# A change to a kernel

A Trainium2 kernel in raw Bass. Each change is traced through the code before it is run; then its result is given, and at the end why.

## The inputs

From the reference program:

~~~python
kernel_name = 'mk_early_fusion_d1_tok_img768_r4_1a9aac'
~~~

The reference program's inputs, by name, type and shape:

~~~text
x: float32 [2, 3, 64, 64]
txt: float32 [2, 128, 192]
L0_tok_W0: float32 [64, 48]
L0_tok_b0: float32 [64]
L0_tok_W1: float32 [64, 192]
L0_tok_b1: float32 [64]
L0_tok_W2: float32 [64, 768]
L0_tok_b2: float32 [64]
L0_tok_Wf: float32 [192, 192]
L0_tok_bf: float32 [192]
L0_tok_idx0: int32 [4096]
L0_tok_idx1: int32 [1024]
L0_tok_idx2: int32 [256]
L0_attn_w_qkv: float32 [192, 576]
L0_attn_b_qkv: float32 [576]
L0_attn_w_out: float32 [192, 192]
L0_attn_b_out: float32 [192]
L0_ffn_w_router: float32 [4, 192]
L0_ffn_gamma1: float32 [192]
L0_ffn_beta1: float32 [192]
L0_ffn_w1: float32 [1344, 192]
L0_ffn_b1: float32 [1344]
L0_ffn_w2: float32 [384, 960]
L0_ffn_b2: float32 [384]
~~~

## The kernel

This version passes the check below. Parts that the changes do not touch are left out, as marked.

~~~python
from contextlib import ExitStack
import numpy as np
import concourse.bass as bass
from concourse import mybir
F32 = mybir.dt.float32
F32R = mybir.dt.float32r
BF16 = mybir.dt.bfloat16
U32 = mybir.dt.uint32
ALU = mybir.AluOpType
ACT = mybir.ActivationFunctionType
AX_X = mybir.AxisListType.X
P = 128
B = 2
IMG = 64
CH = 3
GP = 16
EMBED = 64
D = 192
D2 = D - P
IMG_TOK = 256
TXT_TOK = 128
SEQ = IMG_TOK + TXT_TOK
TOK = B * SEQ
NT = TOK // P
TB = SEQ // P
H = 12
HD = D // H
SLOT = 64
PAIRS = H // 2
HEADS = B * H
GROUP = 3
GROUPS = HEADS // GROUP
AHEAD = 6
VW = HD + 1
MLP = 4 * D
MT = MLP // P
E = 4
CAP = SEQ // 2
BLOCKS = [0, 24, 48, 96, 192]
KC = MT + 2
def constants():
    def interp(n_in):
        pos = np.clip((np.arange(IMG_TOK) + 0.5) * (n_in / IMG_TOK) - 0.5, 0, n_in - 1)
        i0 = np.floor(pos).astype(int)
        i1 = np.minimum(i0 + 1, n_in - 1)
        w = pos - i0
        a = np.zeros((B, n_in, B, IMG_TOK), np.float32)
        for b in range(B):
            a[b, i0, b, np.arange(IMG_TOK)] += (1.0 - w).astype(np.float32)
            a[b, i1, b, np.arange(IMG_TOK)] += w.astype(np.float32)
        return a.reshape(B * n_in, B * IMG_TOK)
    wide = np.zeros((P, P + 512 + 16), np.float32)
    wide[:, :P] = np.eye(P)
    wide[:, P:P + 512] = interp(64)
    wide[:, P + 512 + 7] = 1.0
    small = np.zeros((32, 512 + E * P + B * (D + 1)), np.float32)
    small[:, :512] = interp(16)
    for e in range(E):
        small[[e, E + e, 2 * E + e], 512 + e * P:512 + (e + 1) * P] = 1.0
    for b in range(B):
        at = 512 + E * P + b * (D + 1)
        for e in range(E):
            small[b * E + e, at:at + BLOCKS[e + 1]] = 1.0
            small[b * E + e, at + D] = 1.0
    return wide, small
def ring_uses():
    uses = []
    for step in range(-AHEAD, HEADS + 1):
        head = step + AHEAD
        if head < HEADS:
            uses += [("S", head, qt) for qt in range(TB)]
        if 0 < head <= HEADS and head % GROUP == 0:
            uses.append(("M", head // GROUP - 1))
    return uses
def early_fusion(nc, rows0, rows1, rows2, idx0, idx1, idx2, w0, w1, w2, tok_bias, wf, bf, txt,
                 wqkv, wout, wr, gb, fc1, fc2, wide, small, out):
    uses = ring_uses()
    use_at = {u: n for n, u in enumerate(uses)}
    with ExitStack() as ctx:
        def sb(name, shape, dt=F32):
            return ctx.enter_context(nc.sbuf_tensor(name, shape, dt))
        def sem(name):
            return ctx.enter_context(nc.semaphore(name))
        psum = ctx.enter_context(nc.psum_tensor("psum", [P, 8, 512], F32))
        wide_sb = sb("wide_sb", [P, P + 512 + 16])
        small_sb = sb("small_sb", [32, 512 + E * P + B * (D + 1)])
        eye = wide_sb[:, 0:P]
        interp1 = wide_sb[:, P:P + 512]
        interp2 = small_sb[:, 0:512]
        eye_bf = sb("eye_bf", [P, P], BF16)
        pick_col = sb("pick_col", [P, 15], BF16)
        spread = sb("spread", [3 * E, E, P], BF16)
        masks = small_sb[0:B * E, 512 + E * P:].rearrange("p (b d) -> p b d", b=B)
        ix0 = sb("ix0", [P, 32], U32)
        ix1 = sb("ix1", [P, 8], U32)
        ix2 = sb("ix2", [P, 2], U32)
# ... lines 97 to 102 left out
        wqkv_a = sb("wqkv_a", [P, 3 * D])
        wqkv_b = sb("wqkv_b", [D2 + 1, 3 * D])
# ... lines 105 to 107 left out
        wr_b = sb("wr_b", [D2, E])
        gb_a = sb("gb_a", [P, 2])
        gb_b = sb("gb_b", [D2, 2])
        fc1_a = sb("fc1_a", [P, MLP + 3 * D])
        fc1_b = sb("fc1_b", [D2 + 1, MLP + 3 * D])
        fc2_in = sb("fc2_in", [P, KC, 2 * D])
        fc2_sb = fc2_in[:, :, 0:D]
        gat0 = sb("gat0", [P, 32, 6])
        gat1 = sb("gat1", [P, 8, 24])
        gat2 = sb("gat2", [P, 2, 96])
# ... lines 118 to 122 left out
        turned2 = sb("turned2", [96, 8, B, 16])
        level1 = sb("level1", [P, EMBED])
        level2 = sb("level2", [32, EMBED])
        levels = sb("levels", [EMBED, 3, 512])
        hid = sb("hid", [P, NT, D])
        xn = sb("xn", [P, NT, D])
        stats = sb("stats", [P, NT, 6])
# ... lines 130 to 132 left out
        half = sb("half", [P, NT])
# ... lines 134 to 136 left out
        nat_k = sb("nat_k", [P, 2, H, SLOT])
        q_t = sb("q_t", [P, PAIRS, TOK], F32R)
        k_t = sb("k_t", [P, PAIRS, TOK], F32R)
        v_sb = sb("v_sb", [P, NT, H, VW])
        neg_max = sb("neg_max", [P, 3, TB, GROUP])
        max_row = sb("max_row", [GROUP, 2, SEQ], F32R)
        prob = sb("prob", [P, 3, TB, SEQ])
        den = sb("den", [P, 2, GROUP * TB])
        att = sb("att", [P, NT, D])
        att_a = sb("att_a", [P, TOK])
        att_b = sb("att_b", [D2 + 1, TOK])
# ... lines 148 to 153 left out
        rest = sb("rest", [P, NT, 2, E])
        gate_rows = sb("gate_rows", [3 * E, NT, P], BF16)
        beats = sb("beats", [P, 4, SEQ], BF16)
        ones_row = sb("ones_row", [B * E, SEQ])
        rank = sb("rank", [B * E, SEQ])
        inside = sb("inside", [B * E, SEQ])
        last_rank = sb("last_rank", [B * E, 1])
        room = sb("room", [B * E, 1])
        at_edge = sb("at_edge", [B * E, SEQ])
        place = sb("place", [B * E, SEQ])
        chosen = sb("chosen", [B * E, SEQ])
        weight = sb("weight", [P, NT, E])
        weight_d = sb("weight_d", [P, NT, D])
        acc = sb("acc", [P, NT, D])
        gelu = sb("gelu", [P, MT, TOK])
        gate_all = gelu[:, 0:E, :].rearrange("p c (b n) -> p b c n", b=B)
        z = y0
        in_idx = sem("in_idx")
        in_tok = sem("in_tok")
        in_txt = sem("in_txt")
        in_qkv = sem("in_qkv")
        in_out = sem("in_out")
        in_fc1 = sem("in_fc1")
        in_fc2 = sem("in_fc2")
        got1 = sem("got1")
        got2 = sem("got2")
        got0 = sem("got0")
        consts_ready = sem("consts_ready")
        apart = sem("apart")
        pe_tok = sem("pe_tok")
        ev_tok = sem("ev_tok")
        ev_level = sem("ev_level")
        dve_done = sem("dve_done")
# ... lines 187 to 190 left out
        pe_turn = sem("pe_turn")
        turned = sem("turned")
        qkv_done = sem("qkv_done")
        high_ready = sem("high_ready")
        low_ready = sem("low_ready")
# ... lines 196 to 201 left out
        rows_in = [[sem(f"rows_in_{n}_{layer}") for n in range(GROUPS)] for layer in range(2)]
        s2_done = sem("s2_done")
        exp_ready = sem("exp_ready")
        av_done = sem("av_done")
        norm_ready = sem("norm_ready")
        proj_done = sem("proj_done")
        hid_ready = sem("hid_ready")
        logits_done = sem("logits_done")
# ... lines 210 to 229 left out
        def s1_count(layer, head, qt):
            return layer * HEADS * TB + head * TB + qt + 1
        @block.sync
        def _(sp):
            sp.dma_start(ix1[:], idx1).then_inc(in_idx, 16)
            sp.dma_start(ix2[:], idx2).then_inc(in_idx, 16)
            sp.dma_start(ix0[:], idx0).then_inc(in_idx, 16)
            for dst, src in ((wide_sb, wide), (small_sb, small), (w1_sb, w1), (w2_sb, w2), (w0_sb, w0),
                             (tok_bias_sb, tok_bias), (wf_sb, wf)):
                sp.dma_start(dst[:], src).then_inc(in_tok, 16)
            sp.dma_start(bf_sb[:], bf[0:1, :].to_broadcast([P, D])).then_inc(in_tok, 16)
            for b in range(B):
                sp.dma_start(hid[:, TB * b + TB - 1, :], txt[b]).then_inc(in_txt, 16)
            sp.dma_start(wqkv_a[:], wqkv[0:P]).then_inc(in_qkv, 16)
            sp.dma_start(wqkv_b[:], wqkv[P:]).then_inc(in_qkv, 16)
            sp.dma_start(wout_a[:], wout[0:P]).then_inc(in_out, 16)
            sp.dma_start(wout_b[:], wout[P:]).then_inc(in_out, 16)
            sp.dma_start(wr_a[:], wr[0:P]).then_inc(in_out, 16)
            sp.dma_start(wr_b[:], wr[P:]).then_inc(in_out, 16)
            sp.dma_start(gb_a[:], gb[0:P]).then_inc(in_out, 16)
            sp.dma_start(gb_b[:], gb[P:]).then_inc(in_out, 16)
            sp.dma_start(fc1_a[:], fc1[0:P]).then_inc(in_fc1, 16)
            sp.dma_start(fc1_b[:], fc1[P:]).then_inc(in_fc1, 16)
            sp.dma_start(fc2_in[:, 0:KC - 1, :], fc2[0:(KC - 1) * P].rearrange("(c p) d -> p c d", p=P)).then_inc(in_fc2, 16)
            sp.dma_start(fc2_in[0:D2 + 1, KC - 1, :], fc2[(KC - 1) * P:]).then_inc(in_fc2, 16)
            for layer in range(2):
                for g in range(GROUPS):
                    sp.wait_ge(rows_ready, layer * GROUPS + g + 1)
                    for n in range(GROUP):
                        b, h = divmod(g * GROUP + n, H)
                        at = SLOT * (h % 2) + 3 * HD
                        sp.dma_start(q_t[at:at + 1, h // 2, b * SEQ:(b + 1) * SEQ].bitcast(F32),
                                     max_row[n:n + 1, g % 2, :].bitcast(F32)).then_inc(rows_in[layer][g], 16)
            for t in range(NT):
                b, p = divmod(t, TB)
                sp.wait_ge(z_ready, t + 1)
                sp.dma_start(out[b, p * P:(p + 1) * P, :], z[:, t, :]).then_inc(stored, 16)
            sp.wait_ge(stored, 16 * NT)
        @block.gpsimd
        def _(pool):
            pool.wait_ge(in_idx, 48)
            def gather(dst, rows, index, done):
                nc.gpsimd.indirect_dma_start(
                    out=dst, out_offset=None, in_=rows,
                    in_offset=bass.IndirectOffsetOnAxis(ap=index, axis=0)).then_inc(done, 16)
            for j in range(8):
                gather(gat1[:, j, :], rows1, ix1[:, j:j + 1], got1)
            for j in range(2):
                gather(gat2[:, j, :], rows2, ix2[:, j:j + 1], got2)
            for j in range(32):
                gather(gat0[:, j, :], rows0, ix0[:, j:j + 1], got0)
            pool.wait_ge(consts_ready, 1)
            for n in range(3):
                pool.wait_ge(mv_ready, n + 1)
                pool.tensor_tensor(rstd[:], var_eps[:], half[:], ALU.pow).then_inc(rstd_ready, 1)
        @block.tensor
        def _(pe):
            mm = nc.tensor.matmul
            pe.wait_ge(in_tok, 128)
# ... lines 289 to 324 left out
            def turn(src, t, bank, done):
                nc.tensor.transpose(psum[:, bank, 0:P], src[:, t, 0:P], eye)
                nc.tensor.transpose(psum[0:D2, bank, P:2 * P], src[:, t, P:D], eye).then_inc(done, 1)
            def project(layer, weights, at):
                wa, wb = weights
                def stacks(t):
                    pe.wait_ge(high_ready, 2 * (layer * NT + t + 1))
                    pe.wait_ge(low_ready, layer * NT + t + 1)
                    for u in range(3):
                        n = 3 * (layer * NT + t) + u
                        if n >= 2:
                            pe.wait_ge(stack_ready, n - 1)
                        for i in range(4):
                            c = 4 * u + i
                            nat = (nat_q, nat_k)[c // PAIRS]
                            pair = c % PAIRS
                            last = nc.tensor.transpose(
                                psum[:, 6 + n % 2, i * P:(i + 1) * P],
                                nat[:, t % 2, 2 * pair:2 * pair + 2, :], eye)
                        last.then_inc(stack_psum, 1)
                for t in range(NT):
                    if layer == 0:
                        pe.wait_ge(xn_ready, t + 1)
                        if t >= 2:
                            pe.wait_ge(turned, t - 1)
                        turn(xn, t, 4 + t % 2, pe_turn)
                        pe.wait_ge(turned, t + 1)
                    else:
                        pe.wait_ge(hin_ready, t // TB + 1)
                    if t >= 2:
                        pe.wait_ge(high_ready, 2 * (layer * NT + t - 1))
                        pe.wait_ge(low_ready, layer * NT + t - 1)
                    tok = slice(t * P, (t + 1) * P)
                    for bank, w in ((2 * (t % 2), slice(at, at + 2 * D)),
                                    (2 * (t % 2) + 1, slice(at + 2 * D, at + 3 * D))):
                        n = w.stop - w.start
                        mm(psum[:, bank, 0:n], x_a[:, tok], wa[:, w], start=True, stop=False)
                        last = mm(psum[:, bank, 0:n], x_b[:, tok], wb[:, w], start=False, stop=True)
                    last.then_inc(qkv_done, 1)
                    if t >= 1:
                        stacks(t - 1)
                stacks(NT - 1)
            def attention(layer):
                def free_ring_bank(n):
                    if n < 2:
                        return
                    if uses[n - 2][0] == "S":
                        pe.wait_ge(max_ready, s1_count(layer, uses[n - 2][1], uses[n - 2][2]))
                    else:
                        pe.wait_ge(rows_ready, layer * GROUPS + uses[n - 2][1] + 1)
                def scores_for_max(head):
                    b, h = divmod(head, H)
                    rows = slice(SLOT * (h % 2), SLOT * (h % 2) + 3 * HD)
                    for qt in range(TB):
                        n = use_at[("S", head, qt)]
                        free_ring_bank(n)
                        mm(psum[:, n % 2, 0:SEQ], q_t[rows, h // 2, b * SEQ + qt * P:b * SEQ + (qt + 1) * P],
                           k_t[rows, h // 2, b * SEQ:(b + 1) * SEQ], start=True, stop=True).then_inc(s1_done, 1)
                def turn_maxima(g):
                    n = use_at[("M", g)]
                    free_ring_bank(n)
                    pe.wait_ge(max_ready, s1_count(layer, g * GROUP + GROUP - 1, TB - 1))
                    for qt in range(TB):
                        last = nc.tensor.transpose(psum[0:GROUP, n % 2, qt * P:(qt + 1) * P],
                                                   neg_max[:, g % 3, qt, :], eye)
                    last.then_inc(rows_psum, 1)
                def scores_for_exp(head):
                    b, h = divmod(head, H)
                    rows = slice(SLOT * (h % 2), SLOT * (h % 2) + 3 * HD + 1)
                    if head % GROUP == 0:
                        pe.wait_ge(rows_in[layer][head // GROUP], 16 * GROUP)
                    for kt in range(TB):
                        n = layer * HEADS * TB + head * TB + kt
                        if n >= 4:
                            pe.wait_ge(exp_ready, n - 3)
                        mm(psum[:, 2 + n % 4, 0:SEQ], k_t[rows, h // 2, b * SEQ + kt * P:b * SEQ + (kt + 1) * P],
                           q_t[rows, h // 2, b * SEQ:(b + 1) * SEQ], start=True, stop=True).then_inc(s2_done, 1)
                def weigh_values(head):
                    b, h = divmod(head, H)
                    g, hl = divmod(head, GROUP)
                    if hl == 0 and g >= 2:
                        pe.wait_ge(norm_ready, layer * GROUPS + g - 1)
                    pe.wait_ge(exp_ready, s1_count(layer, head, TB - 1))
                    for qt in range(TB):
                        at = (hl * TB + qt) * VW
                        for kt in range(TB):
                            last = mm(psum[:, 6 + g % 2, at:at + VW], prob[:, head % 3, kt, qt * P:(qt + 1) * P],
                                      v_sb[:, TB * b + kt, h, :], start=kt == 0, stop=kt == TB - 1)
                    last.then_inc(av_done, 1)
                pe.wait_ge(stack_ready, 3 * NT * (layer + 1))
                for step in range(-AHEAD, HEADS + 1):
                    if 0 <= step < HEADS:
                        scores_for_exp(step)
                    head = step + AHEAD
                    if head < HEADS:
                        scores_for_max(head)
                    if 0 < head <= HEADS and head % GROUP == 0:
                        turn_maxima(head // GROUP - 1)
                    if step >= 1:
                        weigh_values(step - 1)
            pe.wait_ge(in_qkv, 32)
            project(0, (wqkv_a, wqkv_b), 0)
            attention(0)
            pe.wait_ge(in_out, 96)
            for t in range(NT):
                pe.wait_ge(norm_ready, GROUPS // B * (t // TB + 1))
                if t >= 2:
                    pe.wait_ge(turned, NT + t - 1)
                turn(att, t, t % 2, pe_turn)
                pe.wait_ge(turned, NT + t + 1)
                if t >= 2:
                    pe.wait_ge(hid_ready, t - 1)
                tok = slice(t * P, (t + 1) * P)
                mm(psum[:, 2 + t % 2, 0:D], att_a[:, tok], wout_a[:], start=True, stop=False)
                mm(psum[:, 2 + t % 2, 0:D], att_b[:, tok], wout_b[:], start=False, stop=True).then_inc(proj_done, 1)
            for t in range(NT):
                pe.wait_ge(xn_ready, NT + t + 1)
# ... lines 442 to 482 left out
            last.then_inc(chosen_psum, 1)
            pe.wait_ge(in_fc1, 32)
            for n in range(B * MT):
                b, f = divmod(n, MT)
# ... lines 487 to 490 left out
                mm(psum[:, 4 + n % 2, 0:SEQ], fc1_a[:, f * P:(f + 1) * P], x_a[:, tok], start=True, stop=False)
                mm(psum[:, 4 + n % 2, 0:SEQ], fc1_b[:, f * P:(f + 1) * P], x_b[:, tok],
                   start=False, stop=True).then_inc(fc1_done, 1)
            project(1, (fc1_a, fc1_b), MLP)
            attention(1)
            for t in range(NT):
                pe.wait_ge(norm_ready, GROUPS + GROUPS // B * (t // TB + 1))
                if t >= 2:
                    pe.wait_ge(turned, 4 * NT + t - 1)
                turn(att, t, t % 2, pe_turn)
                if t == 0:
                    pe.wait_ge(gelu_ready, B * MT)
                if t >= 2:
                    pe.wait_ge(z_ready, t - 1)
# ... lines 505 to 509 left out
                mm(psum[:, 2 + t % 2, 0:D], att_b[:, tok], fc2_sb[0:D2 + 1, MT + 1, :],
                   start=False, stop=True).then_inc(fc2_done, 1)
        @block.scalar
        def _(act):
# ... lines 514 to 522 left out
            def copy_turned(n, bank, dst_a, dst_b):
                t = n % NT
                tok = slice(t * P, (t + 1) * P)
                act.wait_ge(pe_turn, n + 1)
                act.activation(dst_a[:, tok], psum[:, bank, 0:P], ACT.Copy)
                act.activation(dst_b[0:D2, tok], psum[0:D2, bank, P:2 * P], ACT.Copy).then_inc(turned, 1)
# ... lines 529 to 540 left out
            def project(layer):
                for t in range(NT):
                    if layer == 0:
                        copy_turned(t, 4 + t % 2, x_a, x_b)
                    act.wait_ge(qkv_done, layer * NT + t + 1)
                    if t == 0:
                        act.wait_ge(consts_ready, 1)
                    if layer * NT + t >= 2:
                        act.wait_ge(stack_psum, 3 * (layer * NT + t - 1))
                    src = psum[:, 2 * (t % 2), 0:2 * D].rearrange("p (s h d) -> p s h d", s=2, h=H)
                    for s, nat, slots in ((0, nat_q, (0, 2)), (1, nat_k, (0, 1))):
                        dst = nat[:, t % 2].bitcast(F32R)
                        for n, slot in enumerate(slots):
                            last = act.activation(dst[:, :, slot * HD:(slot + 1) * HD], src[:, s], ACT.Copy)
                        last.then_inc(high_ready, 1)
                    if t >= 1:
                        stacks(layer, t - 1)
                stacks(layer, NT - 1)
            def attention(layer):
                for step in range(-AHEAD, HEADS + 1):
                    if 0 <= step < HEADS:
                        for kt in range(TB):
                            n = layer * HEADS * TB + step * TB + kt
                            act.wait_ge(s2_done, n + 1)
                            if layer * HEADS + step >= 3:
                                act.wait_ge(av_done, layer * HEADS + step - 2)
                            act.activation(prob[:, step % 3, kt, :], psum[:, 2 + n % 4, 0:SEQ], ACT.Exp,
                                           scale=float(HD) ** -0.5).then_inc(exp_ready, 1)
                    head = step + AHEAD
                    if 0 < head <= HEADS and head % GROUP == 0:
                        g = head // GROUP - 1
                        act.wait_ge(rows_psum, layer * GROUPS + g + 1)
                        if g >= 2:
                            act.wait_ge(rows_in[layer][g - 2], 16 * GROUP)
                        elif layer:
                            act.wait_ge(rows_in[0][GROUPS - 2 + g], 16 * GROUP)
                        act.activation(max_row[:, g % 2, :], psum[0:GROUP, use_at[("M", g)] % 2, 0:SEQ],
                                       ACT.Copy).then_inc(rows_ready, 1)
            project(0)
            attention(0)
            for t in range(NT):
                copy_turned(NT + t, t % 2, att_a, att_b)
            for t in range(NT):
                copy_turned(2 * NT + t, 4 + t % 2, xf_a, xf_b)
            act.wait_ge(logits_in, 1)
            act.activation(gate[:], gate[:], ACT.Exp).then_inc(exp4_ready, 1)
            for t in range(NT):
                tok = slice(t * P, (t + 1) * P)
                act.wait_ge(pe_turn, 3 * NT + t + 1)
                act.activation(x_a[:, tok], psum[:, 4 + t % 2, 0:P], ACT.Identity, scale=gb_a[:, 0:1], bias=gb_a[:, 1:2])
                act.activation(x_b[0:D2, tok], psum[0:D2, 4 + t % 2, P:2 * P], ACT.Identity,
# ... lines 592 to 595 left out
            for b in range(B):
                for e in range(E):
                    n = b * E + e
                    act.wait_ge(spread_done, n + 1)
                    act.activation(gate_all[:, b, e, :], psum[:, n % 4, 0:SEQ], ACT.Copy).then_inc(gate_all_ready, 1)
            for n in range(B * MT):
                b, f = divmod(n, MT)
                act.wait_ge(fc1_done, n + 1)
                act.activation(gelu[:, f, b * SEQ:(b + 1) * SEQ], psum[:, 4 + n % 2, 0:SEQ], ACT.Gelu).then_inc(gelu_ready, 1)
            project(1)
            attention(1)
            for t in range(NT):
                copy_turned(4 * NT + t, t % 2, att_a, att_b)
        @block.vector
        def _(dve):
            chain = [0]
            def link(instruction):
                chain[0] += 1
                instruction.then_inc(dve_done, 1)
                dve.wait_ge(dve_done, chain[0])
            dve.memset(half[:], -0.5)
            dve.memset(x_b[D2:D2 + 1, :], 1.0)
            dve.memset(att_b[D2:D2 + 1, :], 1.0)
            dve.memset(v_sb[:], 1.0)
            dve.memset(ones_row[:], 1.0)
            dve.memset(nat_q[:], 0.0)
            dve.memset(nat_k[:], 1.0).then_inc(consts_ready, 1)
            dve.wait_ge(in_tok, 128)
# ... lines 624 to 634 left out
            dve.wait_ge(pe_tok, 3)
            dve.tensor_copy(level1[:], psum[:, 2, 0:EMBED]).then_inc(ev_tok, 1)
            dve.wait_ge(pe_tok, 4)
            dve.tensor_copy(level2[:], psum[0:32, 3, 0:EMBED]).then_inc(ev_tok, 1)
            dve.wait_ge(got0, 32 * 16)
            for gt in range(2):
                last = dve.tensor_copy(own0[:, gt], gat0[:, GP * gt:GP * (gt + 1), :].rearrange("p j (b c) -> p b j c", b=B))
            last.then_inc(apart, 1)
# ... lines 643 to 647 left out
            dve.wait_ge(in_txt, 32)
            def layer_norm(n, src, dst, eps, ready):
                for t in range(NT):
                    last = dve.bn_stats(stats[:, t, :], src[:, t, :])
                link(last)
                for t in range(NT):
                    last = dve.bn_aggr(mv[:, t, :], stats[:, t, :])
                link(last)
                dve.tensor_scalar(var_eps[:], mv[:, :, 1], eps, None, ALU.add).then_inc(mv_ready, 1)
                dve.wait_ge(rstd_ready, n + 1)
                for t in range(NT):
                    dve.tensor_scalar(dst[:, t, :], src[:, t, :], mv[:, t, 0:1], rstd[:, t:t + 1],
                                      ALU.subtract, ALU.mult).then_inc(ready, 1)
            def project(layer):
                for t in range(NT):
                    dve.wait_ge(high_ready, 2 * (layer * NT + t + 1))
                    bank = psum[:, 2 * (t % 2), 0:2 * D].rearrange("p (s h d) -> p s h d", s=2, h=H)
                    dve.tensor_tensor(nat_q[:, t % 2, :, HD:2 * HD].bitcast(F32R), bank[:, 0], nat_q[:, t % 2, :, 0:HD], ALU.subtract)
                    dve.tensor_tensor(nat_k[:, t % 2, :, 2 * HD:3 * HD].bitcast(F32R), bank[:, 1], nat_k[:, t % 2, :, 0:HD], ALU.subtract)
                    dve.tensor_copy(v_sb[:, t, :, 0:HD], psum[:, 2 * (t % 2) + 1, 0:D].rearrange("p (h d) -> p h d", h=H))\
                       .then_inc(low_ready, 1)
            def attention(layer):
                def normalise(g):
                    b, h0 = divmod(g * GROUP, H)
                    dve.wait_ge(av_done, layer * HEADS + (g + 1) * GROUP)
                    o = psum[:, 6 + g % 2, 0:GROUP * TB * VW].rearrange("p (n d) -> p n d", d=VW)
                    link(dve.reciprocal(den[:, g % 2, :], o[:, :, HD]))
                    dst = att[:, TB * b:TB * (b + 1), h0 * HD:(h0 + GROUP) * HD].rearrange("p q (h d) -> p h q d", h=GROUP)
                    dve.tensor_tensor(dst, o[:, :, 0:HD].rearrange("p (h q) d -> p h q d", h=GROUP),
                                      den[:, g % 2, :].rearrange("p (h q o) -> p h q o", h=GROUP, o=1).to_broadcast([P, GROUP, TB, HD]),
                                      ALU.mult).then_inc(norm_ready, 1)
                for step in range(-AHEAD, HEADS + 1):
                    head = step + AHEAD
                    if head < HEADS:
                        g, hl = divmod(head, GROUP)
                        for qt in range(TB):
                            dve.wait_ge(s1_done, s1_count(layer, head, qt))
                            if hl == 0 and qt == 0 and g >= 3:
                                dve.wait_ge(rows_psum, layer * GROUPS + g - 2)
                            dve.tensor_reduce(neg_max[:, g % 3, qt, hl:hl + 1], psum[:, use_at[("S", head, qt)] % 2, 0:SEQ],
                                              AX_X, ALU.max, negate=True).then_inc(max_ready, 1)
                    if step >= 1 and step % GROUP == 0:
                        normalise(step // GROUP - 1)
            layer_norm(0, hid, xn, 1e-5, xn_ready)
            project(0)
# ... lines 693 to 723 left out
                dve.tensor_scalar(beats[:, n % 4, :], gate_all[:, b, e, :], gate[:, TB * b + mt, e:e + 1], None,
                                  ALU.is_lt).then_inc(beats_ready, 1)
            dve.wait_ge(counted, B * E * TB)
            link(dve.tensor_copy(rank[:], psum[0:B * E, 6, 0:SEQ]))
            link(dve.tensor_scalar(inside[:], rank[:], float(CAP), None, ALU.is_lt))
            link(dve.tensor_tensor(place[:], rank[:], inside[:], ALU.mult))
            link(dve.tensor_reduce(last_rank[:], place[:], AX_X, ALU.max))
# ... lines 731 to 737 left out
            for b in range(B):
                tok = slice(b * SEQ, (b + 1) * SEQ)
                dve.wait_ge(coef_psum, b + 1)
                dve.tensor_tensor(x_a[:, tok], x_a[:, tok], psum[:, b, 0:SEQ], ALU.mult)
                dve.tensor_tensor(x_b[:, tok], x_b[:, tok], psum[0:D2 + 1, 2 + b, 0:SEQ], ALU.mult).then_inc(hin_ready, 1)
            dve.wait_ge(chosen_psum, 1)
            for b in range(B):
# ... lines 745 to 750 left out
                n = BLOCKS[e + 1] - BLOCKS[e]
                dve.tensor_copy(weight_d[:, :, BLOCKS[e]:BLOCKS[e + 1]],
                                weight[:, :, e:e + 1].to_broadcast([P, NT, n]))
            dve.wait_ge(in_fc2, 32)
            dve.tensor_tensor(fc2_sb[:, 0:KC - 1, :], fc2_in[:, 0:KC - 1, 0:D], fc2_in[:, 0:KC - 1, D:2 * D], ALU.add)
            link(dve.tensor_tensor(fc2_sb[0:D2 + 1, KC - 1, :], fc2_in[0:D2 + 1, KC - 1, 0:D],
                                   fc2_in[0:D2 + 1, KC - 1, D:2 * D], ALU.add))
            project(1)
            attention(1)
            for t in range(NT):
                dve.wait_ge(fc2_done, t + 1)
                link(dve.tensor_tensor(z[:, t, :], psum[:, 2 + t % 2, 0:D], weight_d[:, t, :], ALU.mult))
                dve.tensor_tensor(z[:, t, :], z[:, t, :], acc[:, t, :], ALU.add).then_inc(z_ready, 1)
def kernel(x, txt, L0_tok_W0, L0_tok_b0, L0_tok_W1, L0_tok_b1, L0_tok_W2, L0_tok_b2, L0_tok_Wf, L0_tok_bf,
           L0_tok_idx0, L0_tok_idx1, L0_tok_idx2, L0_attn_w_qkv, L0_attn_b_qkv, L0_attn_w_out, L0_attn_b_out,
# ... lines 766 to 770 left out
    def patches(p):
        h = IMG // p
        t = x.reshape(B, CH, h, p, h, p).transpose(2, 4, 0, 3, 5, 1)
        return t.reshape(h * h, B * p * p * CH)
    def index(name, shape, order):
        i = a[name].view(np.uint32)
        return i.reshape(shape).transpose(order)
    wide, small = constants()
# ... lines 779 to 801 left out
    args = [nc.dram_tensor(k, v.shape, mybir.dt.from_np(v.dtype), kind="ExternalInput").ap() for k, v in arrays.items()]
    out = nc.dram_tensor("out", (B, SEQ, D), F32, kind="ExternalOutput").ap()
# ... lines 804 to 807 left out
~~~

## The check

Each version is built for the chip and then run in the instruction-level simulator with its race detector on. The run must end, and the outputs must be finite and agree with the reference within bounds. A version can fail by a data race, a semaphore race, a deadlock, NaN or inf, wrong values, a read of memory that it has not written, or a refusal by the build. The simulator fills memory that was never written with NaN and refuses most reads of bytes that still belong to an earlier tile.

## Change 1, to the kernel above

~~~diff
--- before.py
+++ after.py
@@ -30,14 +30,18 @@
 HEADS = B * H
 GROUP = 3
 GROUPS = HEADS // GROUP
+POOL_LOW = (0, 1)
 AHEAD = 6
-VW = HD + 1
+GW = GROUP * HD
+VN = GW + GROUP
+VW = 2 * GW + GROUP
 MLP = 4 * D
 MT = MLP // P
 E = 4
 CAP = SEQ // 2
 BLOCKS = [0, 24, 48, 96, 192]
 KC = MT + 2
+MERGE = 512 + E * P + B * (D + 1)
 def constants():
     def interp(n_in):
         pos = np.clip((np.arange(IMG_TOK) + 0.5) * (n_in / IMG_TOK) - 0.5, 0, n_in - 1)
@@ -53,8 +57,10 @@
     wide[:, :P] = np.eye(P)
     wide[:, P:P + 512] = interp(64)
     wide[:, P + 512 + 7] = 1.0
-    small = np.zeros((32, 512 + E * P + B * (D + 1)), np.float32)
-    small[:, :512] = interp(16)
+    small = np.zeros((P, MERGE + VN), np.float32)
+    small[:32, :512] = interp(16)
+    small[:VN, MERGE:] = np.eye(VN)
+    small[VN:VW, MERGE:MERGE + GW] = np.eye(GW)
     for e in range(E):
         small[[e, E + e, 2 * E + e], 512 + e * P:512 + (e + 1) * P] = 1.0
     for b in range(B):
@@ -65,12 +71,14 @@
     return wide, small
 def ring_uses():
     uses = []
-    for step in range(-AHEAD, HEADS + 1):
+    for step in range(-AHEAD, HEADS + 2):
         head = step + AHEAD
         if head < HEADS:
             uses += [("S", head, qt) for qt in range(TB)]
         if 0 < head <= HEADS and head % GROUP == 0:
             uses.append(("M", head // GROUP - 1))
+        if step > GROUP and step % GROUP == 1:
+            uses.append(("O", step // GROUP - 1))
     return uses
 def early_fusion(nc, rows0, rows1, rows2, idx0, idx1, idx2, w0, w1, w2, tok_bias, wf, bf, txt,
                  wqkv, wout, wr, gb, fc1, fc2, wide, small, out):
@@ -83,14 +91,14 @@
             return ctx.enter_context(nc.semaphore(name))
         psum = ctx.enter_context(nc.psum_tensor("psum", [P, 8, 512], F32))
         wide_sb = sb("wide_sb", [P, P + 512 + 16])
-        small_sb = sb("small_sb", [32, 512 + E * P + B * (D + 1)])
+        small_sb = sb("small_sb", [P, MERGE + VN])
         eye = wide_sb[:, 0:P]
         interp1 = wide_sb[:, P:P + 512]
-        interp2 = small_sb[:, 0:512]
+        interp2 = small_sb[0:32, 0:512]
         eye_bf = sb("eye_bf", [P, P], BF16)
         pick_col = sb("pick_col", [P, 15], BF16)
         spread = sb("spread", [3 * E, E, P], BF16)
-        masks = small_sb[0:B * E, 512 + E * P:].rearrange("p (b d) -> p b d", b=B)
+        masks = small_sb[0:B * E, 512 + E * P:MERGE].rearrange("p (b d) -> p b d", b=B)
         ix0 = sb("ix0", [P, 32], U32)
         ix1 = sb("ix1", [P, 8], U32)
         ix2 = sb("ix2", [P, 2], U32)
@@ -108,10 +116,10 @@
         wr_b = sb("wr_b", [D2, E])
         gb_a = sb("gb_a", [P, 2])
         gb_b = sb("gb_b", [D2, 2])
-        fc1_a = sb("fc1_a", [P, MLP + 3 * D])
-        fc1_b = sb("fc1_b", [D2 + 1, MLP + 3 * D])
-        fc2_in = sb("fc2_in", [P, KC, 2 * D])
-        fc2_sb = fc2_in[:, :, 0:D]
+        fc1_a = sb("fc1_a", [P, MLP])
+        fc1_b = sb("fc1_b", [D2 + 1, MLP])
+        fc2_sb = sb("fc2_sb", [P, KC, D])
+        gelu = sb("gelu", [P, MT, TOK])
         gat0 = sb("gat0", [P, 32, 6])
         gat1 = sb("gat1", [P, 8, 24])
         gat2 = sb("gat2", [P, 2, 96])
@@ -123,7 +131,8 @@
         turned2 = sb("turned2", [96, 8, B, 16])
         level1 = sb("level1", [P, EMBED])
         level2 = sb("level2", [32, EMBED])
-        levels = sb("levels", [EMBED, 3, 512])
+        levels = gelu[0:EMBED, 0:2, :].rearrange("p c n -> p (c n)").rearrange("p (l n) -> p l n", l=3)
+        fc2_b = gelu[:, 4:MT, :].rearrange("p c n -> p (c n)").rearrange("p (c d) -> p c d", c=KC)
         hid = sb("hid", [P, NT, D])
         xn = sb("xn", [P, NT, D])
         stats = sb("stats", [P, NT, 6])
@@ -137,11 +146,15 @@
         nat_k = sb("nat_k", [P, 2, H, SLOT])
         q_t = sb("q_t", [P, PAIRS, TOK], F32R)
         k_t = sb("k_t", [P, PAIRS, TOK], F32R)
-        v_sb = sb("v_sb", [P, NT, H, VW])
+        v_sb = sb("v_sb", [P, NT, H, VW + 1], F32R)
+        merge = small_sb[0:VW, MERGE:MERGE + VN]
         neg_max = sb("neg_max", [P, 3, TB, GROUP])
         max_row = sb("max_row", [GROUP, 2, SEQ], F32R)
-        prob = sb("prob", [P, 3, TB, SEQ])
-        den = sb("den", [P, 2, GROUP * TB])
+        prob = sb("prob", [P, 2, TB, SEQ])
+        prob_high = sb("prob_high", [P, 2, TB, SEQ], F32R)
+        prob_low = sb("prob_low", [P, 2, TB, SEQ], F32R)
+        out_t = sb("out_t", [VW, 2, SEQ])
+        den = sb("den", [P, 2, TB, GROUP])
         att = sb("att", [P, NT, D])
         att_a = sb("att_a", [P, TOK])
         att_b = sb("att_b", [D2 + 1, TOK])
@@ -154,18 +167,17 @@
         rest = sb("rest", [P, NT, 2, E])
         gate_rows = sb("gate_rows", [3 * E, NT, P], BF16)
         beats = sb("beats", [P, 4, SEQ], BF16)
-        ones_row = sb("ones_row", [B * E, SEQ])
-        rank = sb("rank", [B * E, SEQ])
-        inside = sb("inside", [B * E, SEQ])
+        ones_row = prob[0:B * E, 1, 2, :]
+        rank = prob[0:B * E, 0, 0, :]
+        inside = prob[0:B * E, 0, 1, :]
         last_rank = sb("last_rank", [B * E, 1])
         room = sb("room", [B * E, 1])
-        at_edge = sb("at_edge", [B * E, SEQ])
-        place = sb("place", [B * E, SEQ])
-        chosen = sb("chosen", [B * E, SEQ])
+        at_edge = prob[0:B * E, 0, 2, :]
+        place = prob[0:B * E, 1, 0, :]
+        chosen = prob[0:B * E, 1, 1, :]
         weight = sb("weight", [P, NT, E])
-        weight_d = sb("weight_d", [P, NT, D])
-        acc = sb("acc", [P, NT, D])
-        gelu = sb("gelu", [P, MT, TOK])
+        weight_d = xn
+        acc = hid
         gate_all = gelu[:, 0:E, :].rearrange("p c (b n) -> p b c n", b=B)
         z = y0
         in_idx = sem("in_idx")
@@ -179,6 +191,7 @@
         got2 = sem("got2")
         got0 = sem("got0")
         consts_ready = sem("consts_ready")
+        v_zeroed = sem("v_zeroed")
         apart = sem("apart")
         pe_tok = sem("pe_tok")
         ev_tok = sem("ev_tok")
@@ -202,7 +215,12 @@
         rows_in = [[sem(f"rows_in_{n}_{layer}") for n in range(GROUPS)] for layer in range(2)]
         s2_done = sem("s2_done")
         exp_ready = sem("exp_ready")
+        high_probs = sem("high_probs")
+        low_probs_v = sem("low_probs_v")
+        low_probs_p = sem("low_probs_p")
         av_done = sem("av_done")
+        out_t_ready = sem("out_t_ready")
+        out_done = sem("out_done")
         norm_ready = sem("norm_ready")
         proj_done = sem("proj_done")
         hid_ready = sem("hid_ready")
@@ -248,10 +266,15 @@
             sp.dma_start(wr_b[:], wr[P:]).then_inc(in_out, 16)
             sp.dma_start(gb_a[:], gb[0:P]).then_inc(in_out, 16)
             sp.dma_start(gb_b[:], gb[P:]).then_inc(in_out, 16)
-            sp.dma_start(fc1_a[:], fc1[0:P]).then_inc(in_fc1, 16)
-            sp.dma_start(fc1_b[:], fc1[P:]).then_inc(in_fc1, 16)
-            sp.dma_start(fc2_in[:, 0:KC - 1, :], fc2[0:(KC - 1) * P].rearrange("(c p) d -> p c d", p=P)).then_inc(in_fc2, 16)
-            sp.dma_start(fc2_in[0:D2 + 1, KC - 1, :], fc2[(KC - 1) * P:]).then_inc(in_fc2, 16)
+            sp.dma_start(fc1_a[:], fc1[0:P, 0:MLP]).then_inc(in_fc1, 16)
+            sp.dma_start(fc1_b[:], fc1[P:, 0:MLP]).then_inc(in_fc1, 16)
+            for half, dst in enumerate((fc2_sb, fc2_b)):
+                cols = slice(half * D, (half + 1) * D)
+                sp.dma_start(dst[:, 0:KC - 1, :], fc2[0:(KC - 1) * P, cols].rearrange("(c p) d -> p c d", p=P)).then_inc(in_fc2, 16)
+                sp.dma_start(dst[0:D2 + 1, KC - 1, :], fc2[(KC - 1) * P:, cols]).then_inc(in_fc2, 16)
+            sp.wait_ge(qkv_done, NT)
+            sp.dma_start(wqkv_a[:], fc1[0:P, MLP:]).then_inc(in_qkv, 16)
+            sp.dma_start(wqkv_b[:], fc1[P:, MLP:]).then_inc(in_qkv, 16)
             for layer in range(2):
                 for g in range(GROUPS):
                     sp.wait_ge(rows_ready, layer * GROUPS + g + 1)
@@ -265,6 +288,12 @@
                 sp.wait_ge(z_ready, t + 1)
                 sp.dma_start(out[b, p * P:(p + 1) * P, :], z[:, t, :]).then_inc(stored, 16)
             sp.wait_ge(stored, 16 * NT)
+        def low_probs(engine, layer, head, kt, done):
+            engine.wait_ge(high_probs, layer * HEADS + head + 1)
+            if layer * HEADS + head >= 2:
+                engine.wait_ge(av_done, layer * HEADS + head - 1)
+            engine.tensor_tensor(prob_low[:, head % 2, kt, :], prob[:, head % 2, kt, :],
+                                 prob_high[:, head % 2, kt, :].bitcast(F32), ALU.subtract).then_inc(done, 1)
         @block.gpsimd
         def _(pool):
             pool.wait_ge(in_idx, 48)
@@ -279,9 +308,15 @@
             for j in range(32):
                 gather(gat0[:, j, :], rows0, ix0[:, j:j + 1], got0)
             pool.wait_ge(consts_ready, 1)
-            for n in range(3):
+            def root(n):
                 pool.wait_ge(mv_ready, n + 1)
                 pool.tensor_tensor(rstd[:], var_eps[:], half[:], ALU.pow).then_inc(rstd_ready, 1)
+            for layer in range(2):
+                for n in range(layer, 2 * layer + 1):
+                    root(n)
+                for head in range(HEADS):
+                    for kt in POOL_LOW:
+                        low_probs(pool, layer, head, kt, low_probs_p)
         @block.tensor
         def _(pe):
             mm = nc.tensor.matmul
@@ -370,6 +405,8 @@
                         return
                     if uses[n - 2][0] == "S":
                         pe.wait_ge(max_ready, s1_count(layer, uses[n - 2][1], uses[n - 2][2]))
+                    elif uses[n - 2][0] == "O":
+                        pe.wait_ge(norm_ready, layer * GROUPS + uses[n - 2][1] + 1)
                     else:
                         pe.wait_ge(rows_ready, layer * GROUPS + uses[n - 2][1] + 1)
                 def scores_for_max(head):
@@ -403,16 +440,29 @@
                     b, h = divmod(head, H)
                     g, hl = divmod(head, GROUP)
                     if hl == 0 and g >= 2:
-                        pe.wait_ge(norm_ready, layer * GROUPS + g - 1)
-                    pe.wait_ge(exp_ready, s1_count(layer, head, TB - 1))
+                        pe.wait_ge(out_t_ready, layer * GROUPS + g - 1)
+                    pe.wait_ge(high_probs, layer * HEADS + head + 1)
+                    for kt in range(TB):
+                        for half in (prob_high, prob_low):
+                            if half is prob_low:
+                                if kt in POOL_LOW:
+                                    pe.wait_ge(low_probs_p, len(POOL_LOW) * (layer * HEADS + head) + POOL_LOW.index(kt) + 1)
+                                else:
+                                    pe.wait_ge(low_probs_v, layer * HEADS + head + 1)
+                            last = mm(psum[0:VW, 6 + g % 2, 0:SEQ], v_sb[:, TB * b + kt, h, 0:VW],
+                                      half[:, head % 2, kt, :], start=hl == 0 and kt == 0 and half is prob_high,
+                                      stop=hl == GROUP - 1 and kt == TB - 1 and half is prob_low)
+                    last.then_inc(av_done, 1)
+                def turn_output(g):
+                    n = use_at[("O", g)]
+                    free_ring_bank(n)
+                    pe.wait_ge(out_t_ready, layer * GROUPS + g + 1)
                     for qt in range(TB):
-                        at = (hl * TB + qt) * VW
-                        for kt in range(TB):
-                            last = mm(psum[:, 6 + g % 2, at:at + VW], prob[:, head % 3, kt, qt * P:(qt + 1) * P],
-                                      v_sb[:, TB * b + kt, h, :], start=kt == 0, stop=kt == TB - 1)
-                    last.then_inc(av_done, 1)
+                        last = mm(psum[:, n % 2, qt * VN:(qt + 1) * VN], out_t[:, g % 2, qt * P:(qt + 1) * P], merge,
+                                  start=True, stop=True)
+                    last.then_inc(out_done, 1)
                 pe.wait_ge(stack_ready, 3 * NT * (layer + 1))
-                for step in range(-AHEAD, HEADS + 1):
+                for step in range(-AHEAD, HEADS + 2):
                     if 0 <= step < HEADS:
                         scores_for_exp(step)
                     head = step + AHEAD
@@ -420,7 +470,9 @@
                         scores_for_max(head)
                     if 0 < head <= HEADS and head % GROUP == 0:
                         turn_maxima(head // GROUP - 1)
-                    if step >= 1:
+                    if step > GROUP and step % GROUP == 1:
+                        turn_output(step // GROUP - 1)
+                    if 1 <= step <= HEADS:
                         weigh_values(step - 1)
             pe.wait_ge(in_qkv, 32)
             project(0, (wqkv_a, wqkv_b), 0)
@@ -430,7 +482,7 @@
                 pe.wait_ge(norm_ready, GROUPS // B * (t // TB + 1))
                 if t >= 2:
                     pe.wait_ge(turned, NT + t - 1)
-                turn(att, t, t % 2, pe_turn)
+                turn(att, t, 4 + t % 2, pe_turn)
                 pe.wait_ge(turned, NT + t + 1)
                 if t >= 2:
                     pe.wait_ge(hid_ready, t - 1)
@@ -491,13 +543,14 @@
                 mm(psum[:, 4 + n % 2, 0:SEQ], fc1_a[:, f * P:(f + 1) * P], x_a[:, tok], start=True, stop=False)
                 mm(psum[:, 4 + n % 2, 0:SEQ], fc1_b[:, f * P:(f + 1) * P], x_b[:, tok],
                    start=False, stop=True).then_inc(fc1_done, 1)
-            project(1, (fc1_a, fc1_b), MLP)
+            pe.wait_ge(in_qkv, 64)
+            project(1, (wqkv_a, wqkv_b), 0)
             attention(1)
             for t in range(NT):
                 pe.wait_ge(norm_ready, GROUPS + GROUPS // B * (t // TB + 1))
                 if t >= 2:
                     pe.wait_ge(turned, 4 * NT + t - 1)
-                turn(att, t, t % 2, pe_turn)
+                turn(att, t, 4 + t % 2, pe_turn)
                 if t == 0:
                     pe.wait_ge(gelu_ready, B * MT)
                 if t >= 2:
@@ -562,10 +615,19 @@
                         for kt in range(TB):
                             n = layer * HEADS * TB + step * TB + kt
                             act.wait_ge(s2_done, n + 1)
-                            if layer * HEADS + step >= 3:
-                                act.wait_ge(av_done, layer * HEADS + step - 2)
-                            act.activation(prob[:, step % 3, kt, :], psum[:, 2 + n % 4, 0:SEQ], ACT.Exp,
+                            if layer * HEADS + step >= 2 and kt == 0:
+                                act.wait_ge(low_probs_v, layer * HEADS + step - 1)
+                                act.wait_ge(low_probs_p, len(POOL_LOW) * (layer * HEADS + step - 1))
+                            act.activation(prob[:, step % 2, kt, :], psum[:, 2 + n % 4, 0:SEQ], ACT.Exp,
                                            scale=float(HD) ** -0.5).then_inc(exp_ready, 1)
+                        act.wait_ge(exp_ready, n + 1)
+                        if layer * HEADS + step >= 2:
+                            act.wait_ge(av_done, layer * HEADS + step - 1)
+                        act.activation(prob_high[:, step % 2], prob[:, step % 2], ACT.Copy).then_inc(high_probs, 1)
+                    if step >= GROUP and step % GROUP == 0:
+                        g = step // GROUP - 1
+                        act.wait_ge(av_done, layer * HEADS + (g + 1) * GROUP)
+                        act.activation(out_t[:, g % 2, :], psum[0:VW, 6 + g % 2, 0:SEQ], ACT.Copy).then_inc(out_t_ready, 1)
                     head = step + AHEAD
                     if 0 < head <= HEADS and head % GROUP == 0:
                         g = head // GROUP - 1
@@ -579,7 +641,7 @@
             project(0)
             attention(0)
             for t in range(NT):
-                copy_turned(NT + t, t % 2, att_a, att_b)
+                copy_turned(NT + t, 4 + t % 2, att_a, att_b)
             for t in range(NT):
                 copy_turned(2 * NT + t, 4 + t % 2, xf_a, xf_b)
             act.wait_ge(logits_in, 1)
@@ -605,7 +667,7 @@
             project(1)
             attention(1)
             for t in range(NT):
-                copy_turned(4 * NT + t, t % 2, att_a, att_b)
+                copy_turned(4 * NT + t, 4 + t % 2, att_a, att_b)
         @block.vector
         def _(dve):
             chain = [0]
@@ -616,8 +678,10 @@
             dve.memset(half[:], -0.5)
             dve.memset(x_b[D2:D2 + 1, :], 1.0)
             dve.memset(att_b[D2:D2 + 1, :], 1.0)
-            dve.memset(v_sb[:], 1.0)
-            dve.memset(ones_row[:], 1.0)
+            dve.memset(v_sb[:].bitcast(F32), 0.0).then_inc(v_zeroed, 1)
+            dve.wait_ge(v_zeroed, 1)
+            for hl in range(GROUP):
+                dve.memset(v_sb[:, :, hl:H:GROUP, GW + hl:GW + hl + 1].bitcast(F32), 1.0)
             dve.memset(nat_q[:], 0.0)
             dve.memset(nat_k[:], 1.0).then_inc(consts_ready, 1)
             dve.wait_ge(in_tok, 128)
@@ -636,6 +700,10 @@
             dve.tensor_copy(level1[:], psum[:, 2, 0:EMBED]).then_inc(ev_tok, 1)
             dve.wait_ge(pe_tok, 4)
             dve.tensor_copy(level2[:], psum[0:32, 3, 0:EMBED]).then_inc(ev_tok, 1)
+            dve.wait_ge(in_fc2, 64)
+            dve.tensor_tensor(fc2_sb[:, 0:KC - 1, :], fc2_sb[:, 0:KC - 1, :], fc2_b[:, 0:KC - 1, :], ALU.add)
+            link(dve.tensor_tensor(fc2_sb[0:D2 + 1, KC - 1, :], fc2_sb[0:D2 + 1, KC - 1, :],
+                                   fc2_b[0:D2 + 1, KC - 1, :], ALU.add))
             dve.wait_ge(got0, 32 * 16)
             for gt in range(2):
                 last = dve.tensor_copy(own0[:, gt], gat0[:, GP * gt:GP * (gt + 1), :].rearrange("p j (b c) -> p b j c", b=B))
@@ -664,19 +732,28 @@
                     bank = psum[:, 2 * (t % 2), 0:2 * D].rearrange("p (s h d) -> p s h d", s=2, h=H)
                     dve.tensor_tensor(nat_q[:, t % 2, :, HD:2 * HD].bitcast(F32R), bank[:, 0], nat_q[:, t % 2, :, 0:HD], ALU.subtract)
                     dve.tensor_tensor(nat_k[:, t % 2, :, 2 * HD:3 * HD].bitcast(F32R), bank[:, 1], nat_k[:, t % 2, :, 0:HD], ALU.subtract)
-                    dve.tensor_copy(v_sb[:, t, :, 0:HD], psum[:, 2 * (t % 2) + 1, 0:D].rearrange("p (h d) -> p h d", h=H))\
-                       .then_inc(low_ready, 1)
+                    v = psum[:, 2 * (t % 2) + 1, 0:D].rearrange("p (g h d) -> p g h d", h=GROUP, d=HD)
+                    dst = v_sb[:, t].rearrange("p (g h) w -> p g h w", h=GROUP)
+                    for hl in range(GROUP):
+                        high = dst[:, :, hl, hl * HD:(hl + 1) * HD]
+                        last = dve.tensor_copy(high, v[:, :, hl, :])
+                    link(last)
+                    for hl in range(GROUP):
+                        high = dst[:, :, hl, hl * HD:(hl + 1) * HD]
+                        last = dve.tensor_tensor(dst[:, :, hl, VN + hl * HD:VN + (hl + 1) * HD], v[:, :, hl, :],
+                                                 high.bitcast(F32), ALU.subtract)
+                    last.then_inc(low_ready, 1)
             def attention(layer):
                 def normalise(g):
                     b, h0 = divmod(g * GROUP, H)
-                    dve.wait_ge(av_done, layer * HEADS + (g + 1) * GROUP)
-                    o = psum[:, 6 + g % 2, 0:GROUP * TB * VW].rearrange("p (n d) -> p n d", d=VW)
-                    link(dve.reciprocal(den[:, g % 2, :], o[:, :, HD]))
-                    dst = att[:, TB * b:TB * (b + 1), h0 * HD:(h0 + GROUP) * HD].rearrange("p q (h d) -> p h q d", h=GROUP)
-                    dve.tensor_tensor(dst, o[:, :, 0:HD].rearrange("p (h q) d -> p h q d", h=GROUP),
-                                      den[:, g % 2, :].rearrange("p (h q o) -> p h q o", h=GROUP, o=1).to_broadcast([P, GROUP, TB, HD]),
+                    dve.wait_ge(out_done, layer * GROUPS + g + 1)
+                    o = psum[:, use_at[("O", g)] % 2, 0:TB * VN].rearrange("p (q n) -> p q n", q=TB)
+                    link(dve.reciprocal(den[:, g % 2], o[:, :, GW:VN]))
+                    dst = att[:, TB * b:TB * (b + 1), h0 * HD:(h0 + GROUP) * HD].rearrange("p q (h d) -> p q h d", h=GROUP)
+                    dve.tensor_tensor(dst, o[:, :, 0:GW].rearrange("p q (h d) -> p q h d", h=GROUP),
+                                      den[:, g % 2].rearrange("p q (h o) -> p q h o", o=1).to_broadcast([P, TB, GROUP, HD]),
                                       ALU.mult).then_inc(norm_ready, 1)
-                for step in range(-AHEAD, HEADS + 1):
+                for step in range(-AHEAD, HEADS + 2):
                     head = step + AHEAD
                     if head < HEADS:
                         g, hl = divmod(head, GROUP)
@@ -686,7 +763,9 @@
                                 dve.wait_ge(rows_psum, layer * GROUPS + g - 2)
                             dve.tensor_reduce(neg_max[:, g % 3, qt, hl:hl + 1], psum[:, use_at[("S", head, qt)] % 2, 0:SEQ],
                                               AX_X, ALU.max, negate=True).then_inc(max_ready, 1)
-                    if step >= 1 and step % GROUP == 0:
+                    if 0 <= step < HEADS:
+                        low_probs(dve, layer, step, TB - 1, low_probs_v)
+                    if step > GROUP and step % GROUP == 1:
                         normalise(step // GROUP - 1)
             layer_norm(0, hid, xn, 1e-5, xn_ready)
             project(0)
@@ -724,6 +803,7 @@
                 dve.tensor_scalar(beats[:, n % 4, :], gate_all[:, b, e, :], gate[:, TB * b + mt, e:e + 1], None,
                                   ALU.is_lt).then_inc(beats_ready, 1)
             dve.wait_ge(counted, B * E * TB)
+            dve.memset(ones_row[:], 1.0)
             link(dve.tensor_copy(rank[:], psum[0:B * E, 6, 0:SEQ]))
             link(dve.tensor_scalar(inside[:], rank[:], float(CAP), None, ALU.is_lt))
             link(dve.tensor_tensor(place[:], rank[:], inside[:], ALU.mult))
@@ -751,10 +831,6 @@
                 n = BLOCKS[e + 1] - BLOCKS[e]
                 dve.tensor_copy(weight_d[:, :, BLOCKS[e]:BLOCKS[e + 1]],
                                 weight[:, :, e:e + 1].to_broadcast([P, NT, n]))
-            dve.wait_ge(in_fc2, 32)
-            dve.tensor_tensor(fc2_sb[:, 0:KC - 1, :], fc2_in[:, 0:KC - 1, 0:D], fc2_in[:, 0:KC - 1, D:2 * D], ALU.add)
-            link(dve.tensor_tensor(fc2_sb[0:D2 + 1, KC - 1, :], fc2_in[0:D2 + 1, KC - 1, 0:D],
-                                   fc2_in[0:D2 + 1, KC - 1, D:2 * D], ALU.add))
             project(1)
             attention(1)
             for t in range(NT):
~~~

### Trace

1. The hunks, in order.
 - Constants: GW=48, VN=51, VW=99, MERGE=1410. `small` becomes [128, 1461] with a merge matrix.
 - `ring_uses` gains "O" entries and runs to step 25.
 - `small_sb`, `interp2` and `masks` are resliced.
 - `fc1_*` lose 3*D columns; `fc2_in` becomes `fc2_sb`; `gelu` moves up; `levels` and `fc2_b` become views of it.
 - `v_sb` grows to [P,6,12,100] F32R. `prob` drops to two slots; `prob_high`, `prob_low` and `out_t` are new; `den` is reshaped.
 - Router rows become views of `prob`; `weight_d = xn`, `acc = hid`.
 - New semaphores: v_zeroed, high_probs, low_probs_v/p, out_t_ready, out_done.
 - SP reloads `wqkv_*`; Pool and DVE compute low parts; PE accumulates transposed outputs and turns them in the ring; ACT splits and evacuates; att turns move to banks 4/5.
 - The DVE fc2 add moves early.

2. Space. Growth: small 204, v_sb 23904, prob_high and prob_low 18432, out_t 3072: 45612. Savings: fc1 4608, fc2 6144, levels 6144, prob 4608, router rows 9216, weight_d and acc 9216: 39936. Net growth is 5676 bytes per partition. The total cannot be formed: lines 97-102, 118-122 and 148-153 are left out. This remains a residual risk, not a finding.

3. Views. `levels`: 2*768 = 1536 = 3*512. `fc2_b`: planes 4..5 hold 1536 = 8*192. The two are disjoint (planes 0..1 and 4..5). After `levels`, ACT next writes `gelu` for gate_all, in the router phase, which follows DVE's layer-0 work and so the early fc2 add. `fc2_b` is written by the DMAs counted in in_fc2: four DMAs give 64, and `dve.wait_ge(in_fc2, 64)` takes all. SP has no wait before issuing them, so there is no cycle. Rows 65..127 of chunk 7 are unwritten, but the add and the matmul take `0:D2 + 1`.

4. Weight reload. Can SP overwrite `wqkv_a` while PE reads it? `sp.wait_ge(qkv_done, NT)` is met by the sixth token tile's last matmul; the tensor engine page of the Trainium skill says matmuls complete in program order. PE's wait for 32 precedes those matmuls, so the later increments cannot help meet it. Layer 1 waits for 64. SP stalls ahead of the row DMAs, but project(0) needs nothing from those.

5. v_sb layout. Zeroing is followed by `dve.wait_ge(v_zeroed, 1)`, then ones at column 48+hl for h%3==hl. High parts go to hl*16, low parts to 51+hl*16, ending at 99. For hl=2: 32..47, column 50, 83..98. `link(last)` separates the high write from its read. The low subtract has one PSUM input. All 99 columns are written before use. The merge matrix maps rows 0..50 to themselves and 51..98 to columns 0..47, so numerator is high plus low and columns 48..50 hold the denominators. The sum column is right because 12 is divisible by 3.

6. Probability slots. Head 2 reuses slot 0. ACT waits low_probs_v >= 1 and low_probs_p >= 2 before the first exp: head 0's subtracts have read prob and prob_high. `act.wait_ge(exp_ready, n + 1)` precedes the Copy; av_done >= 1 frees prob_high from PE. DVE and Pool wait av_done >= head-1 before prob_low. Layer 1 head 0: low_probs_v >= 23, low_probs_p >= 46, av_done >= 23; all counts fit 24 heads per layer. PE waits high_probs head+1 and low_probs_p 2*head+1 or +2, matching Pool's order.

7. Accumulation. Start is true only at hl 0, kt 0, high; 18 matmuls share bank 6+g%2. Does another first_mm hit the bank midway? Stacks are over by `stack_ready`, and the other group uses the other bank. The PSUM page's warning about two open groups in one bank therefore does not apply. Group g>=2 waits out_t_ready g-1, meaning g-2 is evacuated. For layer 1 the first groups follow PE's own turn_output waits.

8. Ring order. PE issues S, M, O in one step, the same order as `ring_uses`. Steps 3-5: S9×3, M2; S10×3, O0; S11×3. S11 qt 1 reuses O0's bank and waits norm_ready 1. DVE reaches normalise(0) at step 4 after low_probs(4), which needs high_probs 5 and av_done 3. ACT step 4 needs scores_for_exp(4), already issued, and av_done 3 from weigh(2) at PE step 3. turn_output(0) waits out_t_ready 1 from ACT step 3. No cycle.

9. Step 3 crossing: ACT waits av_done 3 before copying row maxima g=2. PE's weigh(2) follows turn_maxima(2), whose bank needs max_ready of S9 qt 1 only. S10 qt 1 needs rows_ready 3, but comes after weigh(2). DVE step 3's reduces precede low_probs(3). This closes; step 6 repeats it, with exp_ready 17 needed and head 5 giving 18.

10. Tail: step 17 S23×3, step 18 M7, 19 O5, 22 O6, 25 O7. O6 waits rows_ready 8, O7 waits norm_ready 6. ACT ends at step 24 with out_t g=7 after weigh(23); PE turns it at 25 and DVE normalises at 25. All steps have partners.

11. out_t slot: ACT writes g after av_done 3(g+1); PE issued turn_output(g-1) before that weigh, so g-2 is read. O output is 3*51 = 153 columns; each start clears bits only, and nothing accumulates across them. den [P,3,3] agrees with `o[:, :, GW:VN]`.

12. Att turns: banks 0/1 may still hold O7 while norm_ready is 4; banks 4/5 hold exps that weigh(23) already waited for through high_probs. ACT's copies use the same 4 + t % 2. The later xf turns follow the per-tile turned wait.

13. Router aliases of `prob`. All layer-0 readers precede PE's last weigh, then norm_ready and the router. `ones_row` is memset after `counted` and before the chain of linked operations. Layer 1's exps follow PE's earlier use of the rows through s2_done. `weight_d` in xn is written after chosen_psum, when PE turns are past. Whether lines 745-750 read xn or hid in a conflicting order is left out.

14. Pool: `range(layer, 2 * layer + 1)` gives root 0, then 1 and 2; the visible final tail needs no more. Pool operands are SBUF. The odd stationary width 99 in F32R has no rule in the Trainium skill; its legality rests on the builder.

15. Weighing: no fault appears in the printed lines. The riskiest access is the two-slot prob rewrite, closed by `act.wait_ge(low_probs_p, len(POOL_LOW) * (layer * HEADS + step - 1))` and its low_probs_v twin. The residual doubts are a build refusal over space or the F32R width, and unseen lines around the xn and hid aliases. The forecast is a pass.

Verdict before the run: it passes the check (chance of passing: 72 in 100).

### Result

The version passed the check.

## Why change 1 passed

A near version failed with a data race:

~~~text
PsumBankConflict: PSUM bank conflict (core 0): PE WRITE(psum) and the earlier DVE READ(psum) both use PSUM bank 1, partitions 0-31, and nothing orders them: the earlier instruction is DVE instruction #205 and engine PE is only synchronized with DVE instructions through #203.
Prior Instruction I-3754 : DVE TensorTensor wait:S[dve_done]>=19 out=[dt.float32@att_set+720:[[1152, 128], [192, 3], [1, 48]]] in=[dt.float32@psum_set+512:[[4096, 128], [51, 3], [1, 48]], dt.float32@den_set+9:[[18, 128], [1, 9], [0, 16]]] op=AluOpType.mult  update:S[norm_ready]++1
[cut]
~~~

From that version to this one:

~~~diff
--- before.py
+++ after.py
@@ -483,5 +483,5 @@
                 if t >= 2:
                     pe.wait_ge(turned, NT + t - 1)
-                turn(att, t, t % 2, pe_turn)
+                turn(att, t, 4 + t % 2, pe_turn)
                 pe.wait_ge(turned, NT + t + 1)
                 if t >= 2:
@@ -551,5 +551,5 @@
                 if t >= 2:
                     pe.wait_ge(turned, 4 * NT + t - 1)
-                turn(att, t, t % 2, pe_turn)
+                turn(att, t, 4 + t % 2, pe_turn)
                 if t == 0:
                     pe.wait_ge(gelu_ready, B * MT)
@@ -642,5 +642,5 @@
             attention(0)
             for t in range(NT):
-                copy_turned(NT + t, t % 2, att_a, att_b)
+                copy_turned(NT + t, 4 + t % 2, att_a, att_b)
             for t in range(NT):
                 copy_turned(2 * NT + t, 4 + t % 2, xf_a, xf_b)
@@ -668,5 +668,5 @@
             attention(1)
             for t in range(NT):
-                copy_turned(4 * NT + t, t % 2, att_a, att_b)
+                copy_turned(4 * NT + t, 4 + t % 2, att_a, att_b)
         @block.vector
         def _(dve):
~~~

The weakest place is the seam after `attention(0)`. Ring uses number 72 S, 8 M and 8 O, so O7 is the last, index 87, in bank 1. Its reader, `normalise(7)`, runs last on DVE. The first three att turns wait on DVE only through `pe.wait_ge(norm_ready, GROUPS // B * (t // TB + 1))`, which is 4, not 8.

In the near version `turn(att, t, t % 2, pe_turn)` put tile 1 in bank 1. The message names the DVE multiply: input at element 512, bank 1; output `att_set+720`, token block 3, column 144, so h0 is 9 and the group 7. The visible links to that point total 17 against `dve_done` 19, and layer 1 would need at least 35, so this is layer 0. The PE writer is likely the t = 1 turn.

`turn(att, t, 4 + t % 2, pe_turn)` moves it to banks 4 and 5. Their last layer-0 readers are exps, and `weigh_values(23)` already waited for those through `high_probs`. The layer 1 twins need the same move (not run separately).

The deciding rule is the PSUM page's, and the message's: two engines may not touch one bank and quadrant unordered. In the first kernel's attention, banks 0 and 1 held only scores and maxima; weighted outputs sat in banks 6 and 7.

On a chip. No chip run of this version is shown, and a pass in the simulator leaves that open.

The trace in hindsight. The forecast was right. Step 12 decided it: it saw that "banks 0/1 may still hold O7 while norm_ready is 4" and closed banks 4/5 through `high_probs`. Step 15 nevertheless named the `prob` rewrite as riskiest, while the near run broke at step 12's place.

Recounted: net growth 5676 bytes, ring indices 84 to 87 for M7, O5, O6, O7, and the waits 23, 46 and 23 at layer 1 head 0.

The pass settles for the checker the space doubt of step 2 and the F32R width of step 14. Steps 2 and 13, and step 12's remark on the xf turns, leaned on left-out lines.

To carry over. When a change gives a PSUM bank a new late reader, recheck every later phase that reuses the bank: a wait counted for an earlier part of the work, such as `norm_ready` 4 of 8, does not cover the last reader.
